# A change to a kernel

A Trainium2 kernel in raw Bass for eight cores. Each change is traced through the code before it is run; then its result is given, and at the end why.

## The inputs

From the reference program:

~~~python
kernel_name = 'mk_xattn_seq_d4_seqx_r8_eb9bf3'
~~~

The reference program's inputs, by name, type and shape, before any split over the cores:

~~~text
x: float32 [8, 100, 256]
ctx_1024: float32 [8, 1444, 128]
pos_1xS: int32 [1, 100]
mask_BxS2_bk0: bool [8, 1444]
mask_BxS_ik0: int32 [8, 100]
L0_xattn_ln_q_g: float32 [256]
L0_xattn_ln_q_b: float32 [256]
L0_xattn_Wq: float32 [256, 1024]
L0_xattn_Wkv: float32 [128, 2048]
L0_xattn_Wo: float32 [1024, 256]
L0_xattn_attn_gate: float32 [1]
L0_xattn_ln_ff_g: float32 [256]
L0_xattn_ln_ff_b: float32 [256]
L0_xattn_W1: float32 [256, 1024]
L0_xattn_W2: float32 [1024, 256]
L0_xattn_ff_gate: float32 [1]
L1_xattn_ln_in_w: float32 [256]
L1_xattn_ln_post_attn_w: float32 [256]
L1_xattn_ln_post_cross_w: float32 [256]
L1_xattn_v_qkv: float32 [256, 768]
L1_xattn_l_qkv: float32 [256, 768]
L1_xattn_v_dense: float32 [256, 256]
L1_xattn_l_dense: float32 [256, 256]
L1_xattn_cq_w: float32 [256, 128]
L1_xattn_ckv_w: float32 [128, 256]
L1_xattn_cdense_w: float32 [128, 256]
L1_xattn_v_gate: float32 [256, 688]
L1_xattn_v_up: float32 [256, 688]
L1_xattn_v_down: float32 [688, 256]
L1_xattn_l_gate: float32 [256, 688]
L1_xattn_l_up: float32 [256, 688]
L1_xattn_l_down: float32 [688, 256]
L2_xattn_W_mem: float32 [256, 128]
L2_xattn_W_gate: float32 [256, 512]
L2_xattn_b_gate: float32 [256]
L2_xattn_norm_w: float32 [256]
L3_xattn_W_mem: float32 [256, 128]
L3_xattn_W_gate: float32 [256, 512]
L3_xattn_b_gate: float32 [256]
L3_xattn_norm_w: float32 [256]
~~~

## The kernel

This version passes the check below. Parts that the changes do not touch are left out, as marked.

~~~python
import numpy as np
import concourse.bass as bass
from concourse import mybir
from contextlib import ExitStack
FP32 = mybir.dt.float32
FP32R = mybir.dt.float32r
U8 = mybir.dt.uint8
I32 = mybir.dt.int32
ALU = mybir.AluOpType
ACT = mybir.ActivationFunctionType
AX = mybir.AxisListType
CORES = 8
P = 128
S, D = 100, 256
C = D // P
SK, DM = 1444, 128
HEADS = 16
DH0 = 64
F0 = HEADS * DH0
M0 = F0 // P
HD1, CHD1 = 16, 8
FF1 = 688
FC1 = -(-FF1 // P)
BIG = 3.0e38
CAUSAL = 1.0e30
FMAX = 3.4e38
CHUNKS, FULL = 12, 10
TAIL = (SK - FULL * P) // 2
assert FULL * P + 2 * TAIL == SK
PIECES = [(0, 512), (512, 1024), (1024, SK)]
NP = len(PIECES)
def chunk_rows(c):
    return P if c < FULL else TAIL
def chunk_start(c):
    return c * P if c < FULL else FULL * P + (c - FULL) * TAIL
UNITS0 = [[P] * 4, [P] * 3, [P] * 3, [P, P, HEADS * S - 12 * P]]
QUADS = 4
ROUNDS = HEADS // QUADS
HQ = P // QUADS
EARLY = (3, 2, 6)
RING = 3
TILES1 = ROUNDS * CHUNKS
CVW = 2 * HQ - 2 * CHD1
AHEAD1 = CHUNKS + 3
RING1 = 4
MAX_ROW = 3 * CHD1
QP = 4
def head_at(n):
    return 2 * n if n < HEADS // 2 else 2 * n - HEADS + 1
GU = [[0, 1, 2], [3, 4], [5]]
VEC = {n: k for k, n in enumerate(
    ["ln_q_g", "ln_q_b", "ln_ff_g", "ln_ff_b", "ln_in", "ln_cross", "ln_post", "n2", "n3", "b2", "b3"])}
SIGNS = 2 * len(VEC)
NVEC = SIGNS + 3 + ROUNDS
VAR_BANK = [1, 1, 1, 1, 7, 4, 4]
TOKEN_COL = {2: 0, 5: 1}
def build_layers(nc, ins, out, kparts):
    ctx = ExitStack()
    with ctx:
        def sb(name, shape, dt=FP32):
            return ctx.enter_context(nc.sbuf_tensor(name, shape, dt))
        def sem(name):
            return ctx.enter_context(nc.semaphore(name))
        x = sb("x", [P, C, S])
        xc = sb("xc", [P, C, S])
        xn = sb("xn", [P, C, S])
# ... lines 67 to 100 left out
        early = sb("early", [P, 10240])
        wqkv = sb("wqkv", [P, 2, C, 3 * D])
        wdn1 = sb("wdn1", [P, 2, C, D])
        wcqs = sb("wcqs", [P, C, ROUNDS, P])
        wck = sb("wck", [P, DM])
        wcv = sb("wcv", [P, DM])
        wcd = sb("wcd", [P, D])
        wmem = sb("wmem", [P, 2, C, DM])
        wmemT = sb("wmemT", [P, 2, D])
        wgate = sb("wgate", [P, 2, 4, D])
        ps = ctx.enter_context(nc.psum_tensor("ps", [P, 8, 512], FP32))
        thi, tlo = split[:, 0:SK], split[:, SK:2 * SK]
        nhi, nlo = (split[:, 2 * SK + n * CHUNKS * DM:2 * SK + (n + 1) * CHUNKS * DM]
                    .rearrange("p (c d) -> p c d", c=CHUNKS) for n in range(2))
        kraw = early[:, 0:ROUNDS * SK].rearrange("p (r k) -> p r k", r=ROUNDS)
        kst = split[:, 0:ROUNDS * SK].rearrange("p (r k) -> p r k", r=ROUNDS)
        khi, klo = bias[:, :].bitcast(FP32R), outT[:, 0:SK].bitcast(FP32R)
        qhi, qlo = qr[:, 0, :], qr[:, 1, :]
        qz = qr[:, 0, :].rearrange("p (r g q) -> p r g q", r=ROUNDS, g=QUADS)
        pthi, ptlo = pt[:, :, 0, :], pt[:, :, 1, :]
        mask_u8 = wide[:, 6, 0:SK // 4].bitcast(U8)
        wq = early[:, 0:2048].rearrange("p (c n) -> p c n", c=C)
        wk0 = early[:, 2048:3072].rearrange("p (c n) -> p c n", c=M0)
        wv0 = early[:, 3072:4096]
        wo = early[:, 4096:6144].rearrange("p (c n) -> p c n", c=M0)
# ... lines 126 to 148 left out
        rot = flat[:, 6300:6300 + P]
# ... lines 150 to 165 left out
        fused = flat[:, 600:800].rearrange("p (c t) -> p c t", c=C)
        diag1 = diag[0:S, 0, 0:S]
        def vcol(name, c):
            return vec[:, 2 * VEC[name] + c:2 * VEC[name] + c + 1]
        token_of = vec[0:S, SIGNS:SIGNS + 1]
        q_lo_rows, q_sign = (vec[:, SIGNS + n:SIGNS + n + 1] for n in range(1, 3))
        def round_rows(r):
            return vec[:, SIGNS + 3 + r:SIGNS + 4 + r]
        load = {n: sem(f"load_{n}") for n in [
            "x", "consts", "pos", "ctxT", "wq", "wk0", "mask", "ctx", "wv0", "wo", "w12", "qkv", "rot", "d1", "l1att", "kparts", "kst",
            "mem", "gate", "gu", "down"]}
        consts = sem("consts")
        mean_mm, centred, squared, var_mm = sem("mean_mm"), sem("centred"), sem("squared"), sem("var_mm")
        std_ok, norm_step, norm_ok = sem("std_ok"), sem("norm_step"), sem("norm_ok")
        tok_std, tok_ok, gfold = sem("tok_std"), sem("tok_ok"), sem("gfold")
        gates_ok, pos_ok, cossin_mm, cossin_ok, vm_ok = (
            sem(n) for n in ("gates_ok", "pos_ok", "cossin_mm", "cossin_ok", "vm_ok"))
        DENSE = ["q0", "o0", "f1", "f2", "qk", "rt", "vt", "d1", "cq", "cd", "gu", "dn",
                 "qm2", "qm3", "mc2", "mc3", "g2", "g3"]
        mm = {n: sem(f"{n}_mm") for n in DENSE}
        ev = {n: sem(f"{n}_ev") for n in DENSE if n not in ("rt", "cq", "gu", "mc2", "mc3")}
        xe_l = sem("xe_l")
        ATT = ["q_mm", "q_hi", "q_lo", "t_hi", "t_lo", "n_hi", "n_lo", "bias", "s_mm", "s_neg", "nmax", "p_exp", "rden",
               "diag", "t_mm", "pt_hi", "pt_lo", "pv_mm", "rb_mm", "rb_sb", "o_ev", "c_mm", "c_ev"]
        A0 = {n: sem(f"a0_{n}") for n in ATT}
        A1 = {n: sem(f"a1_{n}") for n in ["q_z", "q_p", "s_mm", "smax", "nmax", "neg_t", "st_mm", "p_exp", "pv_mm",
                                          "pv_cp", "u_ok", "den_mm", "o_ev", "made"]}
        k_mm, k_hi, k_fin, k_st, cv_mm, cv_ok = (sem(n) for n in ("k_mm", "k_hi", "k_fin", "k_st", "cv_mm", "cv_ok"))
        rope, kbd_ok, kbd_p, sa_s, sa_x, sa_den, sa_e, sa_t, sa_pt, sa_pv, sa_rec, sa_rb = (
            sem(n) for n in ("rope", "kbd_ok", "kbd_p", "sa_s", "sa_x", "sa_den", "sa_e", "sa_t", "sa_pt", "sa_pv",
                             "sa_rec", "sa_rb"))
        sa_made, fold_mm, fold_ok = sem("sa_made"), sem("fold_mm"), sem("fold_ok")
        gu_silu, gu_h, gu_v = sem("gu_silu"), sem("gu_h"), sem("gu_v")
        AM = {l: {n: sem(f"a{l}_{n}") for n in ["s_mm", "nmax", "p_exp", "diag", "t_mm", "pt_a", "pt_v",
                                                "pv_mm", "rb_mm", "rb_sb", "o_ev"]} for l in (2, 3)}
        fuse = sem("fuse")
        stored = sem("stored")
        def wait(eng, s, n):
            if n > 0:
                eng.wait_ge(s, n)
        def unit_index(g, u):
            return sum(len(x_) for x_ in UNITS0[:g]) + u
        def unit_col(g, u):
            return P * unit_index(g, u)
        def slot0(g, u):
            return 4 * (g % 2) + u
        def plan0(k):
            if k == len(UNITS0) - 1:
                return []
            pieces = [(k + 1, u, j) for u in range(len(UNITS0[k + 1])) for j in range(NP)]
            n = len(pieces)
            first = 4 if k == 0 else 0
            return [(m * 8 // n if m >= first else -1, it) for m, it in enumerate(pieces)]
        EXPS = [4, 8, 9, 10]
        EXP_LAG = 1
        RDEN0, RB0 = 1, 8
        def piece1(n):
            return n // (QUADS * NP), n // NP % QUADS, n % NP
        STEPS1 = TILES1 // 2
        def pieces_by(t):
            return min(ROUNDS * QUADS * NP, AHEAD1 + t + 1 + min(3, max(t, 0) // 4))
        def pieces1(t):
            return range(pieces_by(t - 1), pieces_by(t))
        NEG_STEP = {}
# ... lines 230 to 234 left out
        def _(sp):
            def ld(dst, src, s):
                sp.dma_start(dst, src).then_inc(load[s], 16)
            ld(x[:, :, :], ins["xT"], "x")
            ld(vec[:, :], ins["vec"], "consts")
# ... lines 240 to 263 left out
            ld(wcd[:, :], ins["wcd"], "l1att")
            for l in range(2):
                ld(wmem[:, l, :, :], ins["wmem"][l], "mem")
                ld(wmemT[:, l, :], ins["wmemT"][l], "mem")
                ld(wgate[:, l, :, :], ins["wgate"][l], "gate")
            sp.wait_ge(A0["t_mm"], len(UNITS0) * CHUNKS)
            ld(rot, ins["rot"], "rot")
            ld(causal, ins["causal"], "rot")
            ld(densel, ins["densel"], "rot")
            sp.wait_ge(mm["o0"], 1)
            for g in range(QUADS):
                ld(kraw[HQ * g + 3 * CHD1:HQ * (g + 1), :, :],
                   ins["kpad"].rearrange("d (r k) -> d r k", r=ROUNDS), "kst")
            sp.wait_ge(k_hi, NP)
            sp.dma_start(kparts[0], khi.bitcast(FP32)).then_inc(load["kparts"], 16)
            sp.wait_ge(k_fin, NP)
            sp.dma_start(kparts[1], klo.bitcast(FP32)).then_inc(load["kparts"], 16)
            sp.wait_ge(load["kparts"], 32)
            for g in range(QUADS):
                for n, part in enumerate((0, 1, 0)):
                    row = HQ * g + n * CHD1
                    ld(kraw[row:row + CHD1, :, :],
                       kparts[part].rearrange("(g r d) k -> g d r k", g=QUADS, r=ROUNDS)[g], "kst")
            sp.wait_ge(mm["f2"], 1)
            sp.wait_ge(k_st, ROUNDS)
            for g in range(2):
                for e in range(2):
                    ld(wgu[:, g, e, :, :], ins["gu"][g, e], "gu")
            for e in range(2):
                ld(wdown[:, e, 0:FC1 - 1, :],
                   ins["down"][e, 0:(FC1 - 1) * P, :].rearrange("(c p) n -> p c n", p=P), "down")
                ld(wdown[0:FF1 % P, e, FC1 - 1, :], ins["down"][e, (FC1 - 1) * P:FF1, :], "down")
            sp.wait_ge(norm_ok, 2 * 4)
            sp.dma_start(out, x[:, :, :]).then_inc(stored, 16)
            sp.wait_ge(stored, 16)
        @block.tensor
        def _(pe):
            def mean(n):
                if n == 0:
                    pe.wait_ge(load["x"], 16)
                    pe.wait_ge(consts, 1)
                else:
                    pe.wait_ge(ev["o0"], 1)
                for c in range(C):
                    last = pe.matmul(ps[:, 0, 0:S], avg[:, :], x[:, c, :], start=c == 0, stop=c == C - 1)
                last.then_inc(mean_mm, 1)
            def var(n):
                pe.wait_ge(squared, n + 1)
                for c in range(C):
                    last = pe.matmul(ps[:, VAR_BANK[n], 0:S], avg[:, :], xn[:, c, :], start=c == 0, stop=c == C - 1)
                if n in TOKEN_COL:
                    for c in range(C):
                        last = pe.matmul(ps[0:S, VAR_BANK[n], P:P + 1], xn[:, c, :], avg[:, 0:1],
                                         start=c == 0, stop=c == C - 1)
                last.then_inc(var_mm, 1)
            def dense(dst, ops):
                for n, (w, v) in enumerate(ops):
                    last = pe.matmul(dst, w, v, start=n == 0, stop=n == len(ops) - 1)
                return last
            def k_piece(j):
                k0, k1 = PIECES[j]
                if j == 0:
                    pe.wait_ge(load["l1att"], 64)
                wait(pe, k_fin, j - 1)
                pe.matmul(ps[:, 6 + j % 2, 0:k1 - k0], wck[:, :], rawT[:, k0:k1], start=True, stop=True).then_inc(k_mm, 1)
            def cv_tile(t):
                if t < 2:
                    pe.wait_ge(k_fin, NP - t)
                else:
                    pe.wait_ge(cv_ok, t - 1)
                for c in range(4 * t, 4 * t + 4):
                    last = pe.matmul(ps[0:chunk_rows(c), 6 + t % 2, (c % 4) * DM:(c % 4 + 1) * DM],
                                     rawT[:, chunk_start(c):chunk_start(c) + chunk_rows(c)], wcv[:, :],
                                     start=True, stop=True)
                last.then_inc(cv_mm, 1)
            def keep_warm(n, bank):
                for _ in range(n):
                    pe.matmul(ps[:, bank, :], qlo[:, 0:P], qlo[:, 0:512], start=True, stop=True)
            def start_clock(n):
                for _ in range(n):
                    pe.matmul(ps[:, 7, 0:P], avg[:, :], ones[:, :], start=True, stop=True)
            pe.wait_ge(consts, 2)
            start_clock(EARLY[0])
            mean(0)
# ... lines 348 to 381 left out
            def t0_tile(k, c):
                tt = k * CHUNKS + c
                if c == 0:
                    pe.wait_ge(a["p_exp"], unit_index(k, len(UNITS0[k]) - 1) + 1)
                wait(pe, a["pt_lo"], tt - RING + 1)
                for u, rows in enumerate(UNITS0[k]):
                    last = pe.transpose(ps[0:chunk_rows(c), 3 + tt % RING, u * P:u * P + rows],
                                        wide[0:rows, slot0(k, u), chunk_start(c):chunk_start(c) + chunk_rows(c)],
                                        ident[0:rows, 0:rows])
                last.then_inc(a["t_mm"], 1)
            def pv0_tile(k, c):
                tt, kr, w = k * CHUNKS + c, chunk_rows(c), sum(UNITS0[k])
                if c == 0:
                    pe.wait_ge(a["n_lo"], 1)
                    wait(pe, a["o_ev"], k)
                pe.wait_ge(a["pt_lo"], tt + 1)
                for i, (lh, rh) in enumerate([(nhi, pthi), (nhi, ptlo), (nlo, pthi)]):
                    last = pe.matmul(ps[:, 6, 0:w], lh[0:kr, c, :], rh[0:kr, tt % RING, 0:w],
                                     start=c == 0 and i == 0, stop=c == CHUNKS - 1 and i == 2)
                last.then_inc(a["pv_mm"], 1)
            def rb0(k):
                pe.wait_ge(a["diag"], k + 1)
                wait(pe, a["rb_sb"], k)
                if k == 0:
                    pe.wait_ge(cossin_ok, 1)
                for u, rows in enumerate(UNITS0[k]):
                    last = pe.matmul(ps[:, 7, u * P:u * P + rows], ones[0:rows, :], diag[0:rows, u, 0:rows],
                                     start=True, stop=True)
                last.then_inc(a["rb_mm"], 1)
            def c0_heads(ns):
                for n in ns:
                    h = head_at(n)
                    r, p_ = DH0 * (h % 2), h // 2
                    last = pe.matmul(ps[r:r + DH0, p_ // 4, (p_ % 4) * S:(p_ % 4 + 1) * S],
                                     wv0[:, h * DH0:(h + 1) * DH0], outT[:, n * S:(n + 1) * S], start=True, stop=True)
                return last
# ... lines 418 to 473 left out
            def experts(w, c0, c1):
                return [(w[:, e, c, c0:c1], xe[:, e, c, :]) for e in range(2) for c in range(C)]
# ... lines 476 to 490 left out
            for m in range(4):
                last = pe.matmul(ps[:, 4, m * S:(m + 1) * S], rot, qk[:, m, :], start=True, stop=True)
            last.then_inc(mm["rt"], 1)
            cv_tile(1)
            cv_tile(2)
            pe.wait_ge(rope, 3)
            for n in range(4):
                pe.wait_ge(kbd_ok if n < 2 else kbd_p, n % 2 + 1)
                pe.matmul(ps[0:S, n, 0:4 * S], qk[:, n // 2, :], kbd[:, 4 * n:4 * n + 4, :], start=False, stop=True)\
                  .then_inc(sa_s, 1)
            pe.wait_ge(load["mem"], 64)
            pe.wait_ge(load["gate"], 32)
            pe.wait_ge(cv_ok, 4)
            for l in range(2):
                for c in range(C):
# ... lines 506 to 530 left out
            pe.wait_ge(xe_l, 2)
            pe.wait_ge(load["d1"], 32)
            for m in range(C):
                last = dense(ps[:, 2 + m, 0:S], experts(wdn1, m * P, (m + 1) * P))
            last.then_inc(mm["d1"], 1)
            keep_warm(2, 4)
            pe.wait_ge(gfold, C)
            pe.wait_ge(ev["d1"], 1)
            for r in range(ROUNDS):
                last = dense(ps[:, 0, r * S:(r + 1) * S], [(wcqs[:, c, r, :], x[:, c, :]) for c in range(C)])
                if r == 1:
                    var(3)
            last.then_inc(mm["cq"], 1)
            b = A1
            def s1_piece(n):
                r, g, j = piece1(n)
                k0, k1 = PIECES[j]
                if n == 0:
                    pe.wait_ge(b["q_z"], 1)
                elif j == 0 and g == 0:
                    pe.wait_ge(b["q_p"], 3 + r)
                if j == 0 and g == 0:
                    pe.wait_ge(k_st, r + 1)
                wait(pe, b["smax"], n - NP + 1)
                pe.matmul(ps[0:S, j, 0:k1 - k0], qz[:, r, g, :], kst[:, r, k0:k1], start=True, stop=True)\
                  .then_inc(b["s_mm"], 1)
            def neg1(r):
                pe.wait_ge(b["nmax"], r + 1)
                if r == 0:
                    pe.wait_ge(fold_ok, 2)
                pe.transpose(ps[:, 7, P:P + S], negs[:, r, :], ident[0:S, 0:S]).then_inc(b["neg_t"], 1)
            def st1_tile(t):
                r, c = divmod(t, CHUNKS)
                kr, ks = chunk_rows(c), chunk_start(c)
                if c == 0:
                    pe.wait_ge(b["q_z"], r + 2)
                wait(pe, b["p_exp"], t - RING + 1)
                pe.matmul(ps[0:kr, 3 + t % RING, 0:QUADS * S], kst[:, r, ks:ks + kr],
                          qz[:, r, :, :].rearrange("p g q -> p (g q)"), start=True, stop=True).then_inc(b["st_mm"], 1)
            def pv1_tile(t):
                r, c = divmod(t, CHUNKS)
                kr, w = chunk_rows(c), HQ // 2 * (r // 2)
                if t == 0:
                    pe.wait_ge(cv_ok, 4)
                    pe.wait_ge(b["made"], 1)
                if c == 0:
# ... lines 577 to 582 left out
            def den1(r):
                pe.wait_ge(b["pv_cp"], r + 1)
                pe.matmul(ps[:, 7, 0:S], densel[:, r, :], csum[:, r, :], start=r == 0, stop=r == ROUNDS - 1)\
                  .then_inc(b["den_mm"], 1)
# ... lines 587 to 620 left out
            def gu_batch(i):
                for g in range(2):
                    for m in GU[i]:
                        rows = min(P, FF1 - m * P)
                        k = (m - GU[i][0]) * S
                        last = dense(ps[0:rows, 2 * i + g, k:k + S],
                                     [(wgu[:, g, e, c, m * P:m * P + rows], xe[:, e, c, :])
                                      for e in range(2) for c in range(C)])
                    last.then_inc(mm["gu"], 1)
            def down_batch(i):
                pe.wait_ge(gu_v, i + 1)
                for c in GU[i]:
                    rows = min(P, FF1 - c * P)
                    for m in range(C):
                        for e in range(2):
                            last = pe.matmul(ps[:, 6 + m, 0:S], wdown[0:rows, e, c, m * P:(m + 1) * P],
                                             hexp[0:rows, e, c, :], start=c == 0 and e == 0,
                                             stop=c == FC1 - 1 and e == 1)
                return last
# ... lines 640 to 645 left out
            for l in (2, 3):
# ... lines 647 to 656 left out
                def gate_x(m):
                    for n in range(C):
                        pe.matmul(ps[:, 5 + 2 * m, 0:S], wgate[:, l - 2, n, m * P:(m + 1) * P], x[:, n, :],
                                  start=n == 0, stop=False)
# ... lines 661 to 671 left out
                def transposes(j):
                    pe.wait_ge(a_["p_exp"], j + 1)
                    for c in range(4 * j, 4 * j + 4):
                        kr, ks = chunk_rows(c), chunk_start(c)
                        bank = 3 + j if j < 2 else 2 if c < FULL else 1
                        last = pe.transpose(ps[0:kr, bank, (c % 4) * S:(c % 4 + 1) * S], probs[:, ks:ks + kr],
                                            ident[0:S, 0:S])
                    last.then_inc(a_["t_mm"], 1)
                def pv(c0, c1):
                    for c in range(c0, c1):
                        kr = chunk_rows(c)
                        last = pe.matmul(ps[:, 6, 0:S], rawn[0:kr, c, :], ptm[0:kr, c * S:(c + 1) * S],
                                         start=c == 0, stop=c == CHUNKS - 1)
                    return last
# ... lines 686 to 701 left out
                for m in range(C):
                    pe.matmul(ps[:, 5 + 2 * m, 0:S], wgate[:, l - 2, 2, m * P:(m + 1) * P], oT, start=False, stop=True)\
                      .then_inc(mm[f"g{l}"], 1)
                for c in range(C):
                    last = pe.matmul(ps[:, 1, c * S:(c + 1) * S], wmemT[:, l - 2, c * P:(c + 1) * P], oT,
                                     start=True, stop=True)
                last.then_inc(mm[f"mc{l}"], 1)
            var(6)
        @block.scalar
        def _(act):
            tables = [0]
            def table(func):
                act.activation(warm[:, tables[0]:tables[0] + 1], eps5[:, 0:1], func)
                tables[0] += 1
            def norm(n, then, centre=False, piece=None, token=None):
                if centre:
                    act.wait_ge(centred, n + 1)
                    src = xc
                else:
                    if n == 2:
                        act.wait_ge(ev["f2"], 1)
                    elif n == 3:
                        act.wait_ge(ev["d1"], 1)
                    elif n == 4:
                        act.wait_ge(ev["cd"], 1)
                    src = x
                if n < 5:
                    act.activation(xn[:, :, :], src[:, :, :], ACT.Square).then_inc(squared, 1)
                if piece is not None:
                    k_hi_piece(piece)
                act.wait_ge(var_mm, n + 1)
                act.activation(rstd[:, :], ps[:, VAR_BANK[n], 0:S], ACT.Sqrt, bias=(eps5 if centre else eps6)[:, 0:1])\
                   .then_inc(std_ok, 1)
                if token is not None:
                    act.activation(rtok[0:S, token:token + 1], ps[0:S, VAR_BANK[n], P:P + 1], ACT.Sqrt,
                                   bias=eps6[0:S, 0:1]).then_inc(tok_std, 1)
                if then is not None:
                    table(then)
            def k_hi_piece(j):
                k0, k1 = PIECES[j]
                act.wait_ge(k_mm, j + 1)
                act.activation(khi[:, k0:k1], ps[:, 6 + j % 2, 0:k1 - k0], ACT.Copy).then_inc(k_hi, 1)
            def k_stack(r):
                if r == 0:
                    act.wait_ge(load["kst"], 16 * 4 * QUADS)
                act.activation(kst[:, r, :], kraw[:, r, :], ACT.Copy).then_inc(k_st, 1)
            def cv_out(t):
                act.wait_ge(cv_mm, t + 1)
                if t == 0:
                    act.wait_ge(A1["made"], 1)
                n = HQ // 2
                for k, (rows, c0, c1) in enumerate([(P, 0, 4)] if t < 2 else [(P, 0, 2), (TAIL, 2, 4)]):
                    bank = ps[0:rows, 6 + t % 2, :].rearrange("p (c g s d) -> p c g s d", c=4, g=QUADS, s=2)
                    for side in range(2):
                        last = act.activation(cvx[0:rows, 4 * t + c0:4 * t + c1, :, side * HQ:side * HQ + n],
                                              bank[:, c0:c1, :, side, :], ACT.Copy)
                    last.then_inc(cv_ok, 1)
            act.wait_ge(consts, 1)
            table(ACT.Sqrt)
            norm(0, ACT.Exp, centre=True)
            act.wait_ge(load["consts"], 32)
            act.activation(tgate[:, :], tgate[:, :], ACT.Tanh).then_inc(gates_ok, 1)
            for half in range(2):
                act.wait_ge(mm["q0"], half + 1)
                act.activation(big8[:, 4 * half:4 * half + 4, :],
                               ps[:, 2 + half, 0:4 * S].rearrange("p (m t) -> p m t", m=4), ACT.Copy, scale=DH0 ** -0.5)\
                   .then_inc(ev["q0"], 1)
            a = A0
            for xq in range(QP):
                act.wait_ge(a["q_mm"], xq + 1)
                act.activation(qhi[:, 4 * S * xq:4 * S * (xq + 1)], ps[:, 4 + xq, 0:4 * S], ACT.Copy).then_inc(a["q_hi"], 1)
            def p0_exp(g, u):
                s, m = slot0(g, u), UNITS0[g][u]
                act.wait_ge(a["nmax"], unit_index(g, u) + 1)
                act.activation(wide[0:m, s, :], wide[0:m, s, :], ACT.Exp, bias=negmax[0:m, s:s + 1], scale=-1.0,
                               accum_out=den[0:m, s:s + 1]).then_inc(a["p_exp"], 1)
            def pt0_hi(k, c):
                tt, kr, w = k * CHUNKS + c, chunk_rows(c), sum(UNITS0[k])
                wait(act, a["pv_mm"], tt - RING + 1)
                act.wait_ge(a["t_mm"], tt + 1)
                act.activation(pthi[0:kr, tt % RING, 0:w], ps[0:kr, 3 + tt % RING, 0:w], ACT.Copy).then_inc(a["pt_hi"], 1)
            def rb0_out(k):
                w = sum(UNITS0[k])
                wait(act, a["o_ev"], k)
                act.wait_ge(a["rb_mm"], k + 1)
                act.activation(rbc[:, 0:w], ps[:, 7, 0:w], ACT.Copy).then_inc(a["rb_sb"], 1)
            def c0_out(half):
                act.wait_ge(a["c_mm"], half + 1)
                act.activation(big8[:, 4 * half:4 * half + 4, :], ps[:, half, 0:4 * S]
                               .rearrange("p (m t) -> p m t", m=4), ACT.Copy).then_inc(a["c_ev"], 1)
            for u in range(len(UNITS0[0])):
                p0_exp(0, u)
# ... lines 794 to 813 left out
            for half in range(2):
                act.wait_ge(mm["f1"], half + 1)
                act.activation(big8[:, 4 * half:4 * half + 4, :],
                               ps[:, 2 + half, 0:4 * S].rearrange("p (m t) -> p m t", m=4), ACT.Gelu)\
# ... lines 818 to 820 left out
            cv_out(0)
            act.wait_ge(mm["qk"], 1)
            for half in range(2):
                act.activation(qk[:, 2 * half:2 * half + 2, :],
                               ps[:, 4, 2 * S * half:2 * S * (half + 1)].rearrange("p (m t) -> p m t", m=2), ACT.Copy,
                               scale=HD1 ** -0.5 if half == 0 else 1.0).then_inc(ev["qk"], 1)
            act.wait_ge(mm["vt"], 1)
            act.wait_ge(sa_made, 2)
            act.wait_ge(tok_ok, 1)
            for i in range(2):
                heads = ps[0:S, 5, 0:D].rearrange("p (h i d) -> p h i d", i=2, d=HD1)
                act.activation(vtok.rearrange("p (h i) d -> p h i d", i=2)[:, :, i, i * HD1:(i + 1) * HD1],
                               heads[:, :, i, :], ACT.Copy, scale=rtok[0:S, 0:1]).then_inc(ev["vt"], 1)
            cv_out(1)
            cv_out(2)
# ... lines 836 to 841 left out
                    act.activation(sself[:, n, h * S:(h + 1) * S], ps[0:S, n, h * S:(h + 1) * S], ACT.Exp,
                                   bias=rec16[0:S, 0, 4 * n + h:4 * n + h + 1]).then_inc(sa_e, 1)
            for n in range(4):
                act.wait_ge(sa_t, n + 1)
                act.activation(ptself[:, n, :], ps[0:S, n, 0:4 * S], ACT.Copy).then_inc(sa_pt, 1)
            for l in range(2):
                act.wait_ge(fold_mm, l + 1)
                act.activation(wgate[:, l, 2, :], ps[:, 6 + l, 0:D], ACT.Copy).then_inc(fold_ok, 1)
            table(ACT.Sqrt)
            k_stack(0)
            norm(3, ACT.Exp)
            for r in range(1, ROUNDS):
                k_stack(r)
            b = A1
            def p1_exp(t):
                kr = chunk_rows(t % CHUNKS)
                wait(act, b["pv_mm"], t - RING1 + 1)
                act.wait_ge(b["st_mm"], t + 1)
                act.activation(pt32[0:kr, t % RING1, 0:QUADS * S], ps[0:kr, 3 + t % RING, 0:QUADS * S], ACT.Exp)\
                   .then_inc(b["p_exp"], 1)
            def pv1_out(r):
                act.wait_ge(b["pv_mm"], CHUNKS * (r + 1))
                act.activation(csum[:, r, :], ps[:, 6, 0:S], ACT.Copy).then_inc(b["pv_cp"], 1)
            for p_ in range(STEPS1 + 1):
                if p_ < STEPS1:
                    p1_exp(2 * p_)
                    p1_exp(2 * p_ + 1)
                if p_ > 0 and 2 * p_ % CHUNKS == 0:
                    pv1_out(2 * p_ // CHUNKS - 1)
            table(ACT.Sqrt)
            norm(4, ACT.Silu)
            for i, ms in enumerate(GU):
# ... lines 874 to 878 left out
            for l in (2, 3):
                a_ = AM[l]
                if l == 3:
                    table(ACT.Sqrt)
                act.wait_ge(mm[f"qm{l}"], 1)
                act.activation(qm, ps[:, 3, 0:S], ACT.Copy, scale=D ** -0.5).then_inc(ev[f"qm{l}"], 1)
                if l == 3:
                    norm(5, ACT.Exp, token=1)
# ... lines 887 to 891 left out
                act.wait_ge(a_["t_mm"], 3)
                act.activation(ptm[:, 8 * S:10 * S], ps[:, 2, 0:2 * S], ACT.Copy).then_inc(a_["pt_a"], 1)
                act.wait_ge(a_["rb_mm"], 1)
                act.activation(rbc[:, 0:S], ps[:, 0, 0:S], ACT.Copy).then_inc(a_["rb_sb"], 1)
                table(ACT.Sigmoid)
                for m in range(C):
                    act.wait_ge(mm[f"g{l}"], m + 1)
                    act.activation(gate[:, m, :], ps[:, 5 + 2 * m, 0:S], ACT.Sigmoid, bias=vcol(f"b{l}", m))\
                       .then_inc(ev[f"g{l}"], 1)
# ... lines 901 to 903 left out
        def _(dve):
            steps = [0]
            def chain(ins_):
                steps[0] += 1
                ins_.then_inc(norm_step, 1)
                dve.wait_ge(norm_step, steps[0])
            def both(ap):
                return ap.unsqueeze(1).to_broadcast([P, C, S])
            def centre(n):
                dve.wait_ge(mean_mm, n + 1)
                dve.tensor_tensor(xc[:, :, :], x[:, :, :], both(ps[:, 0, 0:S]), ALU.subtract).then_inc(centred, 1)
            def norm(n, g, bvec=None, src=x, dst=xn, piece=None):
                if piece is not None:
                    k_lo_piece(piece)
                dve.wait_ge(std_ok, n + 1)
                chain(dve.reciprocal(rstd[:, :], rstd[:, :]))
                if bvec is not None:
                    for c in range(C):
                        last = dve.scalar_tensor_tensor(xn[:, c, :], src[:, c, :], vcol(g, c), rstd[:, :],
                                                        ALU.mult, ALU.mult)
                    chain(last)
                    for c in range(C):
                        dve.tensor_scalar(xn[:, c, :], xn[:, c, :], vcol(bvec, c), None, ALU.add).then_inc(norm_ok, 1)
                    return
                for c in range(C):
                    dve.scalar_tensor_tensor(dst[:, c, :], src[:, c, :], vcol(g, c), rstd[:, :], ALU.mult, ALU.mult)\
                       .then_inc(norm_ok, 1)
            def operands(name, g):
                dve.wait_ge(ev[name], 1)
                dve.wait_ge(vm_ok, 3)
                for e, m in enumerate((vm, lm)):
                    for c in range(C):
                        last = dve.scalar_tensor_tensor(xe[:, e, c, :], x[:, c, :], vcol(g, c), m[:, :], ALU.mult, ALU.mult)
                last.then_inc(xe_l, 1)
            def deviations(n):
                dve.wait_ge(std_ok, n + 1)
                chain(dve.reciprocal(rstd[:, :], rstd[:, :]))
            def token_deviations(k):
                dve.wait_ge(tok_std, k + 1)
                dve.reciprocal(rtok[0:S, k:k + 1], rtok[0:S, k:k + 1]).then_inc(tok_ok, 1)
            def residual(name, bank, gcol=None):
                dve.wait_ge(mm[name], 1)
                if gcol is None:
                    dve.tensor_tensor(x[:, :, :], ps[:, bank:bank + 2, 0:S], x[:, :, :], ALU.add).then_inc(ev[name], 1)
                else:
                    dve.scalar_tensor_tensor(x[:, :, :], ps[:, bank:bank + 2, 0:S], tgate[:, gcol:gcol + 1], x[:, :, :],
                                             ALU.mult, ALU.add).then_inc(ev[name], 1)
            def k_lo_piece(j):
                k0, k1 = PIECES[j]
                dve.wait_ge(k_hi, j + 1)
                dve.tensor_tensor(klo[:, k0:k1], ps[:, 6 + j % 2, 0:k1 - k0], khi[:, k0:k1].bitcast(FP32), ALU.subtract)\
                   .then_inc(k_fin, 1)
# ... lines 956 to 985 left out
            def r0den(g):
                s, e = slot0(g, 0), slot0(g, 0) + len(UNITS0[g])
                dve.wait_ge(a["p_exp"], unit_index(g, len(UNITS0[g]) - 1) + 1)
                wait(dve, a["diag"], g)
                last_rows = UNITS0[g][-1]
                if last_rows < P:
                    dve.reciprocal(rdn[:, s:e - 1], den[:, s:e - 1])
                    dve.reciprocal(rdn[0:last_rows, e - 1:e], den[0:last_rows, e - 1:e]).then_inc(a["rden"], 1)
                else:
                    dve.reciprocal(rdn[:, s:e], den[:, s:e]).then_inc(a["rden"], 1)
            def pt0_lo(k, c):
                tt, kr, w = k * CHUNKS + c, chunk_rows(c), sum(UNITS0[k])
                dve.wait_ge(a["pt_hi"], tt + 1)
                dve.tensor_tensor(ptlo[0:kr, tt % RING, 0:w], ps[0:kr, 3 + tt % RING, 0:w],
                                  pthi[0:kr, tt % RING, 0:w].bitcast(FP32), ALU.subtract).then_inc(a["pt_lo"], 1)
            def o0_ev(k):
                w, c0 = sum(UNITS0[k]), unit_col(k, 0)
                dve.wait_ge(a["pv_mm"], (k + 1) * CHUNKS)
                dve.wait_ge(a["rb_sb"], k + 1)
                dve.tensor_tensor(outT[:, c0:c0 + w], ps[:, 6, 0:w], rbc[:, 0:w], ALU.mult).then_inc(a["o_ev"], 1)
# ... lines 1006 to 1086 left out
            def s1_max(n):
                r, g, j = piece1(n)
                k0, k1 = PIECES[j]
                scores, best = ps[0:S, j, 0:k1 - k0], negmin3[0:S, QUADS * (r % 2) + g, j:j + 1]
                dve.wait_ge(b["s_mm"], n + 1)
                dve.tensor_reduce(best, scores, AX.X, ALU.max).then_inc(b["smax"], 1)
                if (n + 1) % (QUADS * NP) == 0:
                    if r == 0:
                        dve.wait_ge(b["made"], 2)
                    dve.wait_ge(b["smax"], n + 1)
                    dve.tensor_reduce(negs[:, r, MAX_ROW:P:HQ], negmin3[0:S, QUADS * (r % 2):QUADS * (r % 2 + 1), :], AX.X, ALU.max, negate=True)\
                       .then_inc(b["nmax"], 1)
            def neg1_out(r):
                dve.wait_ge(b["neg_t"], r + 1)
                for g in range(QUADS):
                    q = slice(HQ * g, HQ * (g + 1))
                    last = dve.tensor_tensor(qz[q, r, g, :], ps[q, 7, P:P + S], qfin[q, r, :], ALU.add)
                last.then_inc(b["q_z"], 1)
            def u1(r):
                dve.wait_ge(b["pv_cp"], r + 1)
                if r == 0:
                    dve.tensor_scalar(cT, csum[:, r, :], round_rows(r), None, ALU.mult).then_inc(b["u_ok"], 1)
                else:
                    dve.wait_ge(b["u_ok"], r)
                    dve.scalar_tensor_tensor(cT, csum[:, r, :], round_rows(r), cT, ALU.mult, ALU.add).then_inc(b["u_ok"], 1)
# ... lines 1112 to 1138 left out
                def tokens(ap):
                    return ap[0:rows].unsqueeze(1).to_broadcast([rows, len(ms), S])
                def bank(g):
                    return ps[0:rows, 2 * i + g, 0:len(ms) * S].rearrange("p (m t) -> p m t", t=S)
# ... lines 1143 to 1154 left out
            for l in (2, 3):
# ... lines 1156 to 1178 left out
                dve.wait_ge(ev[f"g{l}"], 2)
                dve.wait_ge(mm[f"mc{l}"], 1)
                mc = ps[:, 1, 0:2 * S].rearrange("p (c t) -> p c t", c=C)
                dve.tensor_tensor(gate[:, :, :], mc, gate[:, :, :], ALU.mult).then_inc(fuse, 1)
# ... lines 1183 to 1190 left out
        def _(pool):
            pool.memset(avg[:, :], 1.0 / D)
            pool.memset(eps5[:, :], 1e-5)
            pool.memset(eps6[:, :], 1e-6).then_inc(consts, 1)
            pool.memset(ones[:, :], 1.0)
            pool.memset(vm[:, :], 0.0).then_inc(consts, 1)
            pool.wait_ge(consts, 2)
            pool.wait_ge(load["pos"], 16 * 6)
            pool.tensor_copy(pos_f, pos_i).then_inc(pos_ok, 1)
            pool.wait_ge(pos_ok, 1)
# ... lines 1201 to 1205 left out
            pool.wait_ge(pos_ok, 4)
            pool.wait_ge(load["consts"], 32)
            pool.tensor_scalar(onehot, pos_f[0:S, :], token_of, None, ALU.is_equal).then_inc(pos_ok, 1)
            pool.tensor_scalar(tt_one, tt_i, 1.0, None, ALU.is_equal).then_inc(vm_ok, 1)
            pool.wait_ge(vm_ok, 1)
            pool.tensor_tensor(vm[:, 0:S - 1], tt_one[:, 0:S - 1], tt_one[:, 1:S], ALU.mult).then_inc(vm_ok, 1)
            pool.wait_ge(vm_ok, 2)
            pool.tensor_scalar(lm[:, :], vm[:, :], -1.0, 1.0, ALU.mult, ALU.add).then_inc(vm_ok, 1)
            a = A0
            pool.wait_ge(load["ctx"], 32)
            pool.tensor_copy(nhi[:, 0:FULL, :], rawn[:, 0:FULL, :]).then_inc(a["n_hi"], 1)
            pool.tensor_copy(nhi[0:TAIL, FULL:CHUNKS, :], rawn[0:TAIL, FULL:CHUNKS, :]).then_inc(a["n_hi"], 1)
# ... lines 1218 to 1221 left out
            for g in range(len(UNITS0)):
# ... lines 1223 to 1225 left out
                for u, m in enumerate(UNITS0[g]):
                    last = pool.tensor_scalar(diag[0:m, u, 0:m], ident[0:m, 0:m], rdn[0:m, s + u:s + u + 1], None, ALU.mult)
                last.then_inc(a["diag"], 1)
            pool.wait_ge(load["l1att"], 64)
            for c in range(C):
                pool.tensor_scalar(wcqs[:, c, :, :], wcqs[:, c, :, :], vcol("ln_cross", c), float(np.float32(CHD1 ** -0.5)),
                                   ALU.mult, ALU.mult).then_inc(gfold, 1)
            pool.wait_ge(A0["t_mm"], len(UNITS0) * CHUNKS)
            pool.wait_ge(A0["pv_mm"], len(UNITS0) * CHUNKS)
            pool.wait_ge(load["rot"], 48)
            pool.tensor_copy(ident_r, ident[0:S, 0:S])
            pool.tensor_copy(causal_r, causal).then_inc(sa_made, 1)
            pool.memset(vtok[:, :, :], 0.0).then_inc(sa_made, 1)
            pool.memset(cvx[:, :, :, HQ // 2:HQ], 1.0).then_inc(A1["made"], 1)
            pool.wait_ge(a["rb_mm"], len(UNITS0))
            pool.memset(negs, 0.0).then_inc(A1["made"], 1)
            pool.wait_ge(rope, 3)
            for n in range(2, 4):
                pool.tensor_tensor(kbd[:, 4 * n:4 * n + 4, :], qk[:, 2 + n // 2, :].unsqueeze(1).to_broadcast([P, 4, S]),
# ... lines 1245 to 1248 left out
            rest = slice(S, ROUNDS * S)
            pool.tensor_scalar(qsgn[:, rest].bitcast(FP32R), cqs[:, rest], q_sign, None, ALU.mult).then_inc(b["q_p"], 1)
            pool.wait_ge(b["q_p"], 1)
            pool.tensor_scalar(cqs[:, rest], cqs[:, rest], q_lo_rows, None, ALU.mult).then_inc(b["q_p"], 1)
            pool.wait_ge(b["q_p"], 2)
            pool.tensor_tensor(qfin[:, 1:ROUNDS, :].rearrange("p r q -> p (r q)"), cqs[:, rest], qsgn[:, rest], ALU.add)\
# ... lines 1255 to 1260 left out
            for c in range(C):
                pool.tensor_scalar(wmem[:, 1, c, :], wmem[:, 1, c, :], vcol("n2", c), None, ALU.mult).then_inc(gfold, 1)
    return nc
def _columns(v):
    return v.reshape(C, P).T
def _chunks(w):
    return w.reshape(-1, P, w.shape[1]).transpose(1, 0, 2)
def _stacked(w):
    s = np.zeros((w.shape[0], ROUNDS, QUADS, HQ), w.dtype)
    heads = w.reshape(w.shape[0], QUADS, ROUNDS, CHD1).transpose(0, 2, 1, 3)
    for n in range(3):
        s[:, :, :, n * CHD1:(n + 1) * CHD1] = heads
    return s.reshape(w.shape[0], ROUNDS, P)
# ... lines 1274 to 1276 left out
    rot = np.zeros((P, P), f)
# ... lines 1278 to 1281 left out
    row, col = np.arange(P)[:, None, None], np.arange(P)[None, None, :]
# ... lines 1283 to 1290 left out
def kernel(**inputs):
# ... lines 1292 to 1296 left out
    g1 = lambda k: g["L1_xattn_" + k]
    wkv, ckv = g0("Wkv"), g1("ckv_w")
# ... lines 1299 to 1302 left out
    marks = ([np.arange(P, dtype=f), q_lo, np.where(block_of == 2, f(-1), f(1))]
             + [(block_of == r).astype(f) for r in range(ROUNDS)])
    shared = dict(
        pos=g["pos_1xS"].reshape(S), gates=np.concatenate([g0("attn_gate"), g0("ff_gate")]),
        vec=np.concatenate([_columns(v) for v in vec] + [m[:, None] for m in marks], 1),
        wq=_chunks(g0("Wq")), wk0=_chunks(wkv[:, :F0].T), wv0=wkv[:, F0:], wo=_chunks(g0("Wo")),
        w1=_chunks(g0("W1")), w2=_chunks(g0("W2")),
        qkv=np.stack([_chunks(g1("v_qkv")), _chunks(g1("l_qkv"))]),
        dense1=np.stack([_chunks(g1("v_dense")), _chunks(g1("l_dense"))]),
        wcqs=_stacked(g1("cq_w")).reshape(C, P, ROUNDS, P).transpose(1, 0, 2, 3), wck=ckv[:, :DM], kpad=np.repeat((np.arange(HQ - 3 * CHD1) == 0).astype(f)[:, None], ROUNDS * SK, 1),
        wcv=ckv[:, DM:], wcd=g1("cdense_w"),
        gu=np.stack([np.stack([_chunks(g1(e + k)) for e in ("v_", "l_")]) for k in ("gate", "up")]),
        down=np.stack([g1("v_down"), g1("l_down")]),
        wmem=np.stack([_chunks(g[f"L{n}_xattn_W_mem"]) for n in (2, 3)]),
        wmemT=np.stack([g[f"L{n}_xattn_W_mem"].T for n in (2, 3)]),
        wgate=np.stack([_chunks(g[f"L{n}_xattn_W_gate"].T) for n in (2, 3)]),
        **_constants())
    shared = {n: np.ascontiguousarray(v) for n, v in shared.items()}
    maps = []
    for core in range(CORES):
        own = dict(xT=g["x"][core].T.reshape(C, P, S).transpose(1, 0, 2), ctx=g["ctx_1024"][core],
                   ctxT=g["ctx_1024"][core].T, mask=g["mask_BxS2_bk0"][core], tt=g["mask_BxS_ik0"][core])
        maps.append({"in_" + n: np.ascontiguousarray(v) for n, v in own.items()} | {"in_" + n: v for n, v in shared.items()})
    nc = bacc.Bacc("TRN2", target_bir_lowering=False, num_devices=1)
    aps = {n[3:]: nc.dram_tensor(n, v.shape, mybir.dt.from_np(v.dtype), kind="ExternalInput").ap()
           for n, v in maps[0].items()}
    out = nc.dram_tensor("out_xT", (P, C, S), FP32, kind="ExternalOutput").ap()
    kparts = nc.dram_tensor("kparts", (2, P, SK), FP32, kind="Internal").ap()
    build_layers(nc, aps, out, kparts)
    r = run_bass_kernel_spmd(nc, maps, core_ids=list(range(CORES)))
    return np.stack([r.results[core]["out_xT"].transpose(2, 1, 0).reshape(S, D) for core in range(CORES)])
~~~

## The check

Each version is built for the chip and then run in the instruction-level simulator with its race detector on. The run must end, and the outputs must be finite and agree with the reference within bounds. A version can fail by a data race, a semaphore race, a deadlock, NaN or inf, wrong values, a read of memory that it has not written, or a refusal by the build. The simulator fills memory that was never written with NaN and refuses most reads of bytes that still belong to an earlier tile.

## Change 1, to the kernel above

~~~diff
--- before.py
+++ after.py
@@ -54,7 +54,7 @@
 NVEC = SIGNS + 3 + ROUNDS
 VAR_BANK = [1, 1, 1, 1, 7, 4, 4]
 TOKEN_COL = {2: 0, 5: 1}
-def build_layers(nc, ins, out, kparts):
+def build_layers(nc, ins, out):
     ctx = ExitStack()
     with ctx:
         def sb(name, shape, dt=FP32):
@@ -112,7 +112,6 @@
         thi, tlo = split[:, 0:SK], split[:, SK:2 * SK]
         nhi, nlo = (split[:, 2 * SK + n * CHUNKS * DM:2 * SK + (n + 1) * CHUNKS * DM]
                     .rearrange("p (c d) -> p c d", c=CHUNKS) for n in range(2))
-        kraw = early[:, 0:ROUNDS * SK].rearrange("p (r k) -> p r k", r=ROUNDS)
         kst = split[:, 0:ROUNDS * SK].rearrange("p (r k) -> p r k", r=ROUNDS)
         khi, klo = bias[:, :].bitcast(FP32R), outT[:, 0:SK].bitcast(FP32R)
         qhi, qlo = qr[:, 0, :], qr[:, 1, :]
@@ -172,7 +171,7 @@
         def round_rows(r):
             return vec[:, SIGNS + 3 + r:SIGNS + 4 + r]
         load = {n: sem(f"load_{n}") for n in [
-            "x", "consts", "pos", "ctxT", "wq", "wk0", "mask", "ctx", "wv0", "wo", "w12", "qkv", "rot", "d1", "l1att", "kparts", "kst",
+            "x", "consts", "pos", "ctxT", "wq", "wk0", "mask", "ctx", "wv0", "wo", "w12", "qkv", "rot", "d1", "l1att", "kst0", "kst1", "kst2", "kst3",
             "mem", "gate", "gu", "down"]}
         consts = sem("consts")
         mean_mm, centred, squared, var_mm = sem("mean_mm"), sem("centred"), sem("squared"), sem("var_mm")
@@ -190,7 +189,7 @@
         A0 = {n: sem(f"a0_{n}") for n in ATT}
         A1 = {n: sem(f"a1_{n}") for n in ["q_z", "q_p", "s_mm", "smax", "nmax", "neg_t", "st_mm", "p_exp", "pv_mm",
                                           "pv_cp", "u_ok", "den_mm", "o_ev", "made"]}
-        k_mm, k_hi, k_fin, k_st, cv_mm, cv_ok = (sem(n) for n in ("k_mm", "k_hi", "k_fin", "k_st", "cv_mm", "cv_ok"))
+        k_mm, k_hi, k_fin, k_one, cv_mm, cv_ok = (sem(n) for n in ("k_mm", "k_hi", "k_fin", "k_one", "cv_mm", "cv_ok"))
         rope, kbd_ok, kbd_p, sa_s, sa_x, sa_den, sa_e, sa_t, sa_pt, sa_pv, sa_rec, sa_rb = (
             sem(n) for n in ("rope", "kbd_ok", "kbd_p", "sa_s", "sa_x", "sa_den", "sa_e", "sa_t", "sa_pt", "sa_pv",
                              "sa_rec", "sa_rb"))
@@ -270,22 +269,20 @@
             ld(rot, ins["rot"], "rot")
             ld(causal, ins["causal"], "rot")
             ld(densel, ins["densel"], "rot")
-            sp.wait_ge(mm["o0"], 1)
-            for g in range(QUADS):
-                ld(kraw[HQ * g + 3 * CHD1:HQ * (g + 1), :, :],
-                   ins["kpad"].rearrange("d (r k) -> d r k", r=ROUNDS), "kst")
+            def stack(r, n, part):
+                for g in range(QUADS):
+                    row, of = HQ * g + n * CHD1, HQ * g + r * CHD1
+                    ld(kst[row:row + CHD1, r, :].bitcast(FP32), part[of:of + CHD1, :].bitcast(FP32), f"kst{r}")
+            sp.wait_ge(k_one, 1)
             sp.wait_ge(k_hi, NP)
-            sp.dma_start(kparts[0], khi.bitcast(FP32)).then_inc(load["kparts"], 16)
+            stack(0, 0, khi)
+            stack(0, 2, khi)
             sp.wait_ge(k_fin, NP)
-            sp.dma_start(kparts[1], klo.bitcast(FP32)).then_inc(load["kparts"], 16)
-            sp.wait_ge(load["kparts"], 32)
-            for g in range(QUADS):
-                for n, part in enumerate((0, 1, 0)):
-                    row = HQ * g + n * CHD1
-                    ld(kraw[row:row + CHD1, :, :],
-                       kparts[part].rearrange("(g r d) k -> g d r k", g=QUADS, r=ROUNDS)[g], "kst")
+            stack(0, 1, klo)
+            for r in range(1, ROUNDS):
+                for n, part in enumerate((khi, klo, khi)):
+                    stack(r, n, part)
             sp.wait_ge(mm["f2"], 1)
-            sp.wait_ge(k_st, ROUNDS)
             for g in range(2):
                 for e in range(2):
                     ld(wgu[:, g, e, :, :], ins["gu"][g, e], "gu")
@@ -550,7 +547,7 @@
                 elif j == 0 and g == 0:
                     pe.wait_ge(b["q_p"], 3 + r)
                 if j == 0 and g == 0:
-                    pe.wait_ge(k_st, r + 1)
+                    pe.wait_ge(load[f"kst{r}"], 16 * 3 * QUADS)
                 wait(pe, b["smax"], n - NP + 1)
                 pe.matmul(ps[0:S, j, 0:k1 - k0], qz[:, r, g, :], kst[:, r, k0:k1], start=True, stop=True)\
                   .then_inc(b["s_mm"], 1)
@@ -741,10 +738,6 @@
                 k0, k1 = PIECES[j]
                 act.wait_ge(k_mm, j + 1)
                 act.activation(khi[:, k0:k1], ps[:, 6 + j % 2, 0:k1 - k0], ACT.Copy).then_inc(k_hi, 1)
-            def k_stack(r):
-                if r == 0:
-                    act.wait_ge(load["kst"], 16 * 4 * QUADS)
-                act.activation(kst[:, r, :], kraw[:, r, :], ACT.Copy).then_inc(k_st, 1)
             def cv_out(t):
                 act.wait_ge(cv_mm, t + 1)
                 if t == 0:
@@ -848,10 +841,7 @@
                 act.wait_ge(fold_mm, l + 1)
                 act.activation(wgate[:, l, 2, :], ps[:, 6 + l, 0:D], ACT.Copy).then_inc(fold_ok, 1)
             table(ACT.Sqrt)
-            k_stack(0)
             norm(3, ACT.Exp)
-            for r in range(1, ROUNDS):
-                k_stack(r)
             b = A1
             def p1_exp(t):
                 kr = chunk_rows(t % CHUNKS)
@@ -861,6 +851,8 @@
                    .then_inc(b["p_exp"], 1)
             def pv1_out(r):
                 act.wait_ge(b["pv_mm"], CHUNKS * (r + 1))
+                if r == 0:
+                    act.wait_ge(load["kst3"], 16 * 3 * QUADS)
                 act.activation(csum[:, r, :], ps[:, 6, 0:S], ACT.Copy).then_inc(b["pv_cp"], 1)
             for p_ in range(STEPS1 + 1):
                 if p_ < STEPS1:
@@ -1232,6 +1224,7 @@
                                    ALU.mult, ALU.mult).then_inc(gfold, 1)
             pool.wait_ge(A0["t_mm"], len(UNITS0) * CHUNKS)
             pool.wait_ge(A0["pv_mm"], len(UNITS0) * CHUNKS)
+            pool.memset(kst.bitcast(FP32), 1.0).then_inc(k_one, 1)
             pool.wait_ge(load["rot"], 48)
             pool.tensor_copy(ident_r, ident[0:S, 0:S])
             pool.tensor_copy(causal_r, causal).then_inc(sa_made, 1)
@@ -1309,7 +1302,7 @@
         w1=_chunks(g0("W1")), w2=_chunks(g0("W2")),
         qkv=np.stack([_chunks(g1("v_qkv")), _chunks(g1("l_qkv"))]),
         dense1=np.stack([_chunks(g1("v_dense")), _chunks(g1("l_dense"))]),
-        wcqs=_stacked(g1("cq_w")).reshape(C, P, ROUNDS, P).transpose(1, 0, 2, 3), wck=ckv[:, :DM], kpad=np.repeat((np.arange(HQ - 3 * CHD1) == 0).astype(f)[:, None], ROUNDS * SK, 1),
+        wcqs=_stacked(g1("cq_w")).reshape(C, P, ROUNDS, P).transpose(1, 0, 2, 3), wck=ckv[:, :DM],
         wcv=ckv[:, DM:], wcd=g1("cdense_w"),
         gu=np.stack([np.stack([_chunks(g1(e + k)) for e in ("v_", "l_")]) for k in ("gate", "up")]),
         down=np.stack([g1("v_down"), g1("l_down")]),
@@ -1327,7 +1320,6 @@
     aps = {n[3:]: nc.dram_tensor(n, v.shape, mybir.dt.from_np(v.dtype), kind="ExternalInput").ap()
            for n, v in maps[0].items()}
     out = nc.dram_tensor("out_xT", (P, C, S), FP32, kind="ExternalOutput").ap()
-    kparts = nc.dram_tensor("kparts", (2, P, SK), FP32, kind="Internal").ap()
-    build_layers(nc, aps, out, kparts)
+    build_layers(nc, aps, out)
     r = run_bass_kernel_spmd(nc, maps, core_ids=list(range(CORES)))
     return np.stack([r.results[core]["out_xT"].transpose(2, 1, 0).reshape(S, D) for core in range(CORES)])
~~~

### Trace

1. Hunks in the diff's order.
   - `build_layers` loses `kparts`.
   - The `kraw` view of `early` goes.
   - Load semaphores `kparts` and `kst` become `kst0` to `kst3`.
   - `k_st` becomes `k_one`.
   - SP: the `kpad` loads, the DRAM round trip and the wait on `k_st` go. `stack` copies rows of `khi`/`klo` from SBUF to `kst`.
   - PE: `s1_piece` waits on `load[f"kst{r}"]` for 192.
   - ACT: `k_stack` and its four calls go, and `pv1_out(0)` waits on `kst3`.
   - Pool: a memset of `kst` to 1.0 is added.
   - Host: `kpad` and the DRAM tensor `kparts` go.

2. Names. The printed lines keep no use of `kraw`, `k_st`, `load["kst"]`, `load["kparts"]` or `ins["kpad"]`. `aps` is built from `maps[0]`, so the input disappears together with its reader. The call and the signature agree.

3. Semaphore number. Load goes from 21 to 23 names. The others are 16 small ones up to `gfold` and `vm_ok`, 18 `mm`, 13 `ev`, `xe_l`, 23 in A0, 14 in A1, 6 for K and context V, 12 for self attention, 3, 3, 22 and 2. The total is about 156.

4. Row coverage of `kst`. `stack(r, n, part)` for g = 0..3 writes rows 32g + 8n to 32g + 8n + 7 of round r, from source rows 32g + 8r.
   - First: r=0, n=0, g=0 takes source rows 0..7 to rows 0..7.
   - Middle: r=2, n=1, g=1 takes source rows 48..55 of `klo` to rows 40..47.
   - Last: r=3, n=2, g=3 takes source rows 120..127 of `khi` to rows 112..119.

   The old rearrange `(g r d)` with r=4, d=8 gives the same source row 32g + 8r + d, and the old order (0, 1, 0) is hi, lo, hi. Round 0 is issued as n=0, n=2, n=1 with khi, khi, klo, the same content.

5. Rows 24..31 of each group. The old `kpad` gave 1 on row 24 and 0 on rows 25..31; now all eight are 1.0. Does that change scores? `_stacked` fills only the first 24 of 32 columns, so the projected query is zero on rows 24..31. `negs` is zeroed and written only at `MAX_ROW:P:HQ`, which is rows 24, 56, 88 and 120. `neg1_out` adds the two, so `qz` on rows 25..31 is 0 + 0, and 1.0 times 0 adds nothing. Row 24 still carries the negated maximum times 1. In the forward score pass row 24 of `qz` should be zero as before. Values stay.

6. Counts. Each round gets 3 calls of 4 DMAs, 12 times 16 = 192 = `16 * 3 * QUADS`. The wait asks for the full total of a semaphore used by no other round, so no partial completions can meet it. The Trainium skill's page on DMA says only the full count means the data landed; that holds here.

7. The memset against older contents of `split`. `kst` covers columns 0..5775. `thi`/`tlo` cover 0..2887, `nhi` 2888..4423, `nlo` 4424..5959. The memset follows `pool.wait_ge(A0["t_mm"], 48)` and `pool.wait_ge(A0["pv_mm"], 48)`. The last `pv0_tile` is the last reader of `nhi` and `nlo`. Score matmuls precede `p_exp`, which `t0_tile` waits for, so `thi` and `tlo` are finished too. Whether some view in lines 126 to 148 uses `split` between this point and the old `k_stack` time is not printed.

8. Memset against the copies. SP runs `sp.wait_ge(k_one, 1)` before any `stack`, and the memset increments `k_one` on completion. PE never waits on `k_one` itself, but its wait on `kst{r}` comes after DMAs issued behind it. Rows 24..31 are therefore also ordered.

9. Sources. `khi` pieces come from `k_hi_piece`, incremented into `k_hi`; SP waits for NP = 3. `klo` waits for `k_fin` = 3. Both precede the DMAs that read them. `k_lo_piece` also reads `khi`; reads against reads are harmless.

10. Overwriting the sources. `khi` is `bias` and `klo` is `outT[:, 0:SK]`. Earlier the reads ended before SP passed `load["kparts"]` 32, and through `k_stack(0)` ACT could not do `norm(3)` before that. That link is now gone. Which later buffer lies on these bytes? The added wait in `pv1_out(0)` points at `csum`. Copies for rounds 1 and 2 also read the sources. Pieces reach n=12 in the lead-in of 15, so PE waits on `kst1`. With `pieces_by(7)` = 24 and `pieces_by(8)` = 26, piece 24 with its wait on `kst2` belongs to t=8, ahead of tile 11 if each step issues its pieces with its tile. ACT waits `pv_mm` 12 first and then `kst3`. All four rounds are then covered before `csum` is written. A further view such as `cqs` or `qfin` on these bytes would lose its ordering, but its definition is left out.

11. Deadlock. SP waits on `k_one`, then `k_hi` and `k_fin`. Pool's memset needs A0 progress and loads that SP issued earlier. K pieces need `load["l1att"]`, whose DMAs were issued earlier in SP's order, and `rot` is issued before this block as well. SP then needs `mm["f2"]`, which does not depend on `kst`. The `kst3` wait on ACT depends only on SP. No cycle.

12. `early` and the `gu` loads. The removed `k_st` wait protected `kraw` in `early[:, 0:5776]`, which has no reader now. `wq`, `wk0`, `wv0` and `wo` are read before `f2`, and `mm["f2"]` still gates the loads. The old early write of `kraw` needed `mm["o0"]`; nothing writes there now until `f2`.

13. Legality of the DMAs. Source and destination are both bitcast to FP32, so SP's queue has no cast. The Trainium skill's DMA page allows casts only from GpSimd, and a float32r destination always casts; the bitcast avoids that. Each side has 8 partitions in dim 0 and one contiguous run of 1444 elements, inside its tensor. Descriptor counts are tiny.

14. Float32r contents. The matmul reads `kst` as float32r. Before, ACT rounded on the way in. `khi` was written as FP32R by ACT and `klo` as FP32R by DVE, so the copied bits are rounded already, and 1.0 is exact. Values agree. Does a builder check want an FP32R-typed writer? `ident_r` is made by a copy of exact 0/1 values, which hints at such a rule, yet the printed lines do not state one, and the Trainium skill does not say. This stays a risk.

15. The memset is on Pool into SBUF, a legal place, over all 128 partitions. ACT neighbours: `norm(3)` follows `table(ACT.Sqrt)` directly and waits `ev["d1"]` itself; it took no data from `k_stack`. `p1_exp` waits `st_mm`, which PE issues behind its `kst` waits.

16. Weighing. No printed line gives a fault. The riskiest new access is the late read of `khi`/`klo` by the round 1 to 3 copies, closed for `csum` by `act.wait_ge(load["kst3"], 16 * 3 * QUADS)` and PE's waits on `kst1` and `kst2`. What remains is a refusal over unrounded float32r writers, or a race on a view not printed. The forecast is a pass, with moderate confidence.

Verdict before the run: it passes the check (chance of passing: 62 in 100).

### Result

The version passed the check. It also gave the right result on a Trainium2 chip.

## Why change 1 passed

A near version failed with a semaphore race:

~~~text
SemaphoreRace: PE (I-1043) waits for semaphore $115 load_kst >= 192, which can be met by SP (I-91) (incremented it to 16), SP (I-92) (incremented it to 32), SP (I-93) (incremented it to 48), SP (I-94) (incremented it to 64), SP (I-95) (incremented it to 80), SP (I-96) (incremented it to 96), SP (I-97) (incremented it to 112), SP (I-98) (incremented it to 128), SP (I-100) (incremented it to 144), SP (I-101) (incremented it to 160), SP (I-102) (incremented it to 176), SP (I-103) (incremented it to 192) and also by SP (I-128) (incremented it to 592), SP (I-129) (incremented it to 608), SP (I-130) (incremented it to 624), SP (I-131) (incremented it to 640), SP (I-132) (incremented it to 656), SP [cut]
~~~

From that version to this one:

~~~diff
--- before.py
+++ after.py
@@ -172,5 +172,5 @@
             return vec[:, SIGNS + 3 + r:SIGNS + 4 + r]
         load = {n: sem(f"load_{n}") for n in [
-            "x", "consts", "pos", "ctxT", "wq", "wk0", "mask", "ctx", "wv0", "wo", "w12", "qkv", "rot", "d1", "l1att", "kst",
+            "x", "consts", "pos", "ctxT", "wq", "wk0", "mask", "ctx", "wv0", "wo", "w12", "qkv", "rot", "d1", "l1att", "kst0", "kst1", "kst2", "kst3",
             "mem", "gate", "gu", "down"]}
         consts = sem("consts")
@@ -273,5 +273,5 @@
                 for g in range(QUADS):
                     row, of = HQ * g + n * CHD1, HQ * g + r * CHD1
-                    ld(kst[row:row + CHD1, r, :].bitcast(FP32), part[of:of + CHD1, :].bitcast(FP32), "kst")
+                    ld(kst[row:row + CHD1, r, :].bitcast(FP32), part[of:of + CHD1, :].bitcast(FP32), f"kst{r}")
             sp.wait_ge(k_one, 1)
             sp.wait_ge(k_hi, NP)
@@ -548,5 +548,5 @@
                     pe.wait_ge(b["q_p"], 3 + r)
                 if j == 0 and g == 0:
-                    pe.wait_ge(load["kst"], 16 * 3 * QUADS * (r + 1))
+                    pe.wait_ge(load[f"kst{r}"], 16 * 3 * QUADS)
                 wait(pe, b["smax"], n - NP + 1)
                 pe.matmul(ps[0:S, j, 0:k1 - k0], qz[:, r, g, :], kst[:, r, k0:k1], start=True, stop=True)\
@@ -852,4 +852,6 @@
             def pv1_out(r):
                 act.wait_ge(b["pv_mm"], CHUNKS * (r + 1))
+                if r == 0:
+                    act.wait_ge(load["kst3"], 16 * 3 * QUADS)
                 act.activation(csum[:, r, :], ps[:, 6, 0:S], ACT.Copy).then_inc(b["pv_cp"], 1)
             for p_ in range(STEPS1 + 1):
~~~

The easiest place to break was the wait that replaced `k_st`: each round of `kst` is filled by DMAs whose completions are not ordered among themselves. In the near version all four rounds incremented one semaphore, and PE waited for `16 * 3 * QUADS * (r + 1)`. The message shows the round 0 wait, `load_kst >= 192`. The first twelve DMAs bring the count to 192, but others, such as SP (I-128), which takes it to 592, could meet it as well. Nothing orders those later increments behind PE's wait or behind the twelve increments that it counts, so 192 did not prove that round 0 had landed. The Trainium skill's DMA page states the same hazard for DMAs in flight that share one semaphore.

Here `f"kst{r}"` gives each round its own semaphore. It receives exactly 3 × 4 × 16 = 192, so `pe.wait_ge(load[f"kst{r}"], 16 * 3 * QUADS)` is met only by the full set. The starting kernel put the loads on one semaphore too, but ACT waited for their whole total, 16 × 4 × 4 = 256, and PE then counted ACT's `k_st`.

The same diff adds ACT's wait on `kst3` before the first `csum` write. The likely purpose is to order the last copies before later writes over their source bytes; the message does not name this. The near version lacked this wait as well, but it failed on `load_kst`, and no version with separate semaphores and without this wait is shown.

The trace in hindsight. The forecast was right, and step 6 decided it: a separate semaphore per round with a full total of 192. Step 5 holds: `_stacked` fills only the first 24 of 32 columns, so the projected query is zero on rows 24..31. Step 3's "about 156" recounts as 21 + 2 and its listed groups: 23 + 16 + 18 + 13 + 1 + 23 + 14 + 6 + 12 + 3 + 3 + 22 + 2 = 156, which holds. Steps 7 and 10 rested on left-out lines, among them the definition of `csum`; step 10 also guessed the order of pieces and tiles. The pass settles the float32r doubt of step 14 and the aliasing doubts for the checker.

To carry over. When an intermediate copy that gathered many DMAs is removed and a consumer waits on the DMAs directly in parts, check that each part has its own semaphore, or that the increments of later parts are ordered after the wait or after the increments that it counts, and that the wait asks for its full total.
